# A change to a kernel

A Trainium2 kernel in raw Bass for eight cores. Each change is traced through the code before it is run; then its result is given, and at the end why.

## The inputs

From the reference program:

~~~python
kernel_name = 'mk_seq_postln_d1_jaxref_r8_890d24'
_drawn_inputs = setup_inputs
def setup_inputs(seed: int=0):
    np.random.seed(seed)
    _w = jnp.asarray
    def _L0_attn_setup():
        import jax, jax.numpy as jnp
        import numpy as np
        B, S, HID = (2, 256, 256)
        NH, D_NOPE, D_ROPE, D_Q, D_V, LORA = (16, 128, 64, 192, 128, 64)
        SCALE = D_Q ** (-0.5)
        EPS = 1e-06
        def _rms_norm(x, weight, eps=EPS):
            xf = x.astype(jnp.float32)
            var = jnp.mean(xf * xf, axis=-1, keepdims=True)
            return (weight * (xf * jax.lax.rsqrt(var + eps))).astype(x.dtype)
        def _rotate_half(x):
            half = x.shape[-1] // 2
            return jnp.concatenate([-x[..., half:], x[..., :half]], axis=-1)
        key = jax.random.key(seed)
        ks = jax.random.split(key, 5)
        return {'hidden_states': jax.random.normal(ks[0], (B, S, HID), dtype=jnp.float32), 'Wq': jax.random.normal(ks[1], (NH * D_Q, HID), dtype=jnp.float32) * 0.02, 'Wkva': jax.random.normal(ks[2], (LORA + D_ROPE, HID), dtype=jnp.float32) * 0.02, 'kv_a_norm_weight': jnp.ones((LORA,), dtype=jnp.float32), 'Wkvb': jax.random.normal(ks[3], (NH * (D_NOPE + D_V), LORA), dtype=jnp.float32) * 0.02, 'Wo': jax.random.normal(ks[4], (HID, NH * D_V), dtype=jnp.float32) * 0.02, 'cos': jnp.ones((1, D_ROPE), dtype=jnp.float32), 'sin': jnp.zeros((1, D_ROPE), dtype=jnp.float32)}
    _L0_attn_in = _L0_attn_setup()
    def _L0_ffn_setup():
        import jax, jax.numpy as jnp
        import numpy as np
        DIM_IN = 256
        DIM_HIDDEN = 1024
        key = jax.random.key(seed)
        k_x, k_g, k_u, k_d = jax.random.split(key, 4)
        s_in = 1.0 / np.sqrt(DIM_IN)
        s_hid = 1.0 / np.sqrt(DIM_HIDDEN)
        x = jax.random.normal(k_x, (4, 256, DIM_IN), dtype=jnp.float32)
        w_gate = jax.random.uniform(k_g, (DIM_HIDDEN, DIM_IN), jnp.float32, -s_in, s_in)
        w_up = jax.random.uniform(k_u, (DIM_HIDDEN, DIM_IN), jnp.float32, -s_in, s_in)
        w_down = jax.random.uniform(k_d, (DIM_IN, DIM_HIDDEN), jnp.float32, -s_hid, s_hid)
        return {'x': x, 'w_gate': w_gate, 'w_up': w_up, 'w_down': w_down}
    _L0_ffn_in = _L0_ffn_setup()
    _d = {'L0_attn_hidden_states': _L0_attn_in['hidden_states'], 'L0_attn_Wq': _L0_attn_in['Wq'], 'L0_attn_Wkva': _L0_attn_in['Wkva'], 'L0_attn_kv_a_norm_weight': _L0_attn_in['kv_a_norm_weight'], 'L0_attn_Wkvb': _L0_attn_in['Wkvb'], 'L0_attn_Wo': _L0_attn_in['Wo'], 'L0_attn_cos': _L0_attn_in['cos'], 'L0_attn_sin': _L0_attn_in['sin'], 'L0_ffn_w_gate': _L0_ffn_in['w_gate'], 'L0_ffn_w_up': _L0_ffn_in['w_up'], 'L0_ffn_w_down': _L0_ffn_in['w_down']}
    _x0 = _d['L0_attn_hidden_states']
    _d['L0_attn_hidden_states'] = jax.random.normal(jax.random.fold_in(jax.random.key(seed), 1), (8, 256, 256), dtype=_x0.dtype)
    del _x0
    return _d
def setup_inputs(seed=0):
    import zlib
    import numpy as np
    out = dict(_drawn_inputs(seed))
    spreads = {'L0_attn_kv_a_norm_weight': (1.0, 0.6),
     'L0_attn_cos': (1.0, 0.6),
     'L0_attn_sin': (0.0, 0.8)}
    factors = {'L0_attn_Wq': 8.0}
    for name, (base, spread) in spreads.items():
        noise = np.random.default_rng([zlib.crc32(name.encode()), seed]).standard_normal(out[name].shape)
        drawn = base * np.exp(spread * noise) if base else spread * noise
        out[name] = jnp.asarray(drawn.astype(out[name].dtype))
    for name, factor in factors.items():
        out[name] = (out[name] * factor).astype(out[name].dtype)
    return out
~~~

## The kernel

This version passes the check below.

~~~python
from contextlib import ExitStack
import numpy as np
import concourse.bass as bass
from concourse import mybir
from concourse.alu_op_type import AluOpType as ALU
F32 = mybir.dt.float32
F32R = mybir.dt.float32r
ACT = mybir.ActivationFunctionType
N_CORES = 8
P = 128
S, HID = 256, 256
NH, NOPE, ROPE, DV, LORA = 16, 128, 64, 128, 64
DQ = NOPE + ROPE
FF = 1024
NT = S // P
NC = HID // P
NP = NH // 2
NJ = FF // P
NL = 4
ND = 2
WF = 2 * 2 * NC * P
A_SLOTS, B_SLOTS, F_SLOTS = 4, 3, 3
PROJECTED = {NP - 2: [0], NP - 1: [1, 2, 3]}
SPLIT_IN = [[], [0], [1], [2], [3], [4], [], []]
FIRST_POOL = 5
SCALE = float(DQ) ** -0.5
RMS_EPS = 1e-6
LN_EPS = 1e-5
MASKED = -3.0e38
TOP = 3.4e38
CAUSAL = 3 * P
WA_K, WA_PE, WA = 2 * HID, 2 * HID + 2 * LORA, 2 * HID + 2 * LORA + NC * 2 * ROPE
HALF = ROPE // 2
AT_SIN, AT_NORM, LINE = ROPE, 2 * ROPE, 2 * ROPE + LORA
ROW_SAME, ROW_SWAP, ROW = LORA, LORA + ROPE, LORA + 2 * ROPE
WB_O, WB = 2 * LORA, 2 * LORA + 2 * HID
def layer(nc, xt_in, wkva, line_in, wa, wb, wff, out):
    with ExitStack() as ctx:
        def sb(name, shape, dt=F32):
            return ctx.enter_context(nc.sbuf_tensor(name, shape, dt))
        def pb(name, shape):
            return ctx.enter_context(nc.psum_tensor(name, shape, F32))
        def sem(name):
            return ctx.enter_context(nc.semaphore(name))
        warm = sb("warm", [P, S], F32R)
        ident = sb("ident", [P, P])
        mask = sb("mask", [P, 2 * P])
        ones = sb("ones", [P, P])
        line = sb("line", [1, LINE])
        row = sb("row", [P, ROW])
        cs_sq = sb("cs_sq", [1, 2 * ROPE])
        cs_prod = sb("cs_prod", [1, ROPE])
        spread = sb("spread", [P, ROW])
        k_raw, k_swap = (sb(n, [P, NT, ROPE]) for n in ("k_raw", "k_swap"))
        mhalf = sb("mhalf", [P, 2])
        wkvat = sb("wkvat", [P, NC, P])
        wa_raw = sb("wa_raw", [P, A_SLOTS, WA])
        wb_raw = sb("wb_raw", [P, B_SLOTS, WB])
        ff_raw = sb("ff_raw", [P, F_SLOTS, WF])
        a_hi, a_lo = (sb(f"a_{n}", [P, NC, NH, P], F32R) for n in ("hi", "lo"))
        b_hi, b_lo = (sb(f"b_{n}", [P, NP, HID], F32R) for n in ("hi", "lo"))
        ff_hi, ff_lo = (sb(f"ff_{n}", [P, NL + ND, WF], F32R) for n in ("hi", "lo"))
        xt = sb("xt", [P, NC, S])
        xt_hi, xt_lo = (sb(f"xt_{n}", [P, NC, S], F32R) for n in ("hi", "lo"))
        ckv = sb("ckv", [P, NT, P])
        squares = sb("squares", [P, NT, LORA])
        ssq, msq, rms = (sb(n, [P, NT]) for n in ("ssq", "msq", "rms"))
        kt = sb("kt", [P, P])
        kt_hi, kt_lo = (sb(f"kt_{n}", [P, S], F32R) for n in ("hi", "lo"))
        q0 = sb("q0", [P, 2, 2, P])
        q1_hi, q1_lo = (sb(f"q1_{n}", [P, 2, 2, P], F32R) for n in ("hi", "lo"))
        prob = sb("prob", [P, 2, 2, CAUSAL])
        nmax, rowsum, rrow = (sb(n, [P, 2, 2, NT]) for n in ("nmax", "rowsum", "rrow"))
        pt = sb("pt", [P, 2, CAUSAL])
        o_hi, o_lo = (sb(f"o_{n}", [P, NP, S], F32R) for n in ("hi", "lo"))
        res = sb("res", [P, NT, HID])
        stats = sb("stats", [P, NT, 6])
        moments = sb("moments", [P, NT, 2])
        vareps, rstd = sb("vareps", [P, NT]), sb("rstd", [P, NT])
        x1, y = sb("x1", [P, NT, HID]), sb("y", [P, NT, HID])
        x1t_hi, x1t_lo = (sb(f"x1t_{n}", [P, NC, S], F32R) for n in ("hi", "lo"))
        act_g = sb("act_g", [P, 2, S])
        h_sum = sb("h_sum", [P, 2, S])
        h_hi, h_lo = o_hi, o_lo
        q_ps = pb("q_ps", [P, 2, S])
        s_ps = [pb(f"s_ps{h}", [P, 512]) for h in range(2)]
        t_ps = [pb(f"t_ps{h}", [P, 512]) for h in range(2)]
        o_ps = pb("o_ps", [P, 2, S])
        o_bank = o_ps[:, :, :].rearrange("p h s -> p (h s)")
        early_q_ps = o_ps
        a_ps = pb("a_ps", [P, 512])
        b_ps = pb("b_ps", [P, 512])
        ckv_ps, kt_ps, spread_ps = t_ps[1], t_ps[0], b_ps
        out_ps = [a_ps, q_ps[:, :, :].rearrange("p h s -> p (h s)")]
        x1t_ps = t_ps
        gu_ps = [s_ps[0], s_ps[1], t_ps[0], t_ps[1]]
        dn_ps = [o_bank, b_ps]
        line_loaded, xt_loaded, wkva_loaded = (sem(f"{n}_loaded") for n in ("line", "xt", "wkva"))
        wa_loaded = [sem(f"wa{s}_loaded") for s in range(NP)]
        wb_loaded = [sem(f"wb{s}_loaded") for s in range(NP)]
        ff_loaded = [sem(f"ff{i}_loaded") for i in range(NL + ND)]
        stored = sem("stored")
        zeroed, ident_ready, mask_ready, mhalf_ready, warm_ready = (
            sem(f"{n}") for n in ("zeroed", "ident_ready", "mask_ready", "mhalf_ready", "warm_ready"))
        row_products, row_ready, spread_done, spread_ready, k_swapped = (
            sem(n) for n in ("row_products", "row_ready", "spread_done", "spread_ready", "k_swapped"))
        ckv_done, ckv_ready, ssq_ready, msq_ready, rms_ready, c_ready = (
            sem(n) for n in ("ckv_done", "ckv_ready", "ssq_ready", "msq_ready", "rms_ready", "c_ready"))
        kt_done, kt_hi_ready, kt_lo_ready, xt_hi_ready, xt_lo_ready = (
            sem(n) for n in ("kt_done", "kt_hi_ready", "kt_lo_ready", "xt_hi_ready", "xt_lo_ready"))
        a_done, a_hi_ready, a_lo_ready, pe_hi_ready, pe_lo_ready = (
            sem(n) for n in ("a_done", "a_hi_ready", "a_lo_ready", "pe_hi_ready", "pe_lo_ready"))
        b_done, b_hi_ready, b_lo_ready = sem("b_done"), sem("b_hi_ready"), sem("b_lo_ready")
        q_done, q_act_ready, q_lo_ready = sem("q_done"), sem("q_act_ready"), sem("q_lo_ready")
        s_done, max_ready, exp_ready, rrow_ready, prob_ready, t_done, pt_ready = (
            [sem(f"{n}{h}") for h in range(2)] for n in (
                "s_done", "max_ready", "exp_ready", "rrow_ready", "prob_ready", "t_done", "pt_ready"))
        o_done, o_hi_ready, o_lo_ready = (sem(n) for n in ("o_done", "o_hi_ready", "o_lo_ready"))
        gu_hi_ready, gu_lo_ready, dn_hi_ready, dn_lo_ready = (
            sem(n) for n in ("gu_hi_ready", "gu_lo_ready", "dn_hi_ready", "dn_lo_ready"))
        late_hi_ready, late_lo_ready = sem("late_hi_ready"), sem("late_lo_ready")
        out_done, sum_ready, stats_ready, moments_ready, vareps_ready, rstd_ready, x1_ready, y_ready = (
            sem(n) for n in ("out_done", "sum_ready", "stats_ready", "moments_ready", "vareps_ready", "rstd_ready",
                             "x1_ready", "y_ready"))
        x1t_done, x1t_hi_ready, x1t_lo_ready = sem("x1t_done"), sem("x1t_hi_ready"), sem("x1t_lo_ready")
        gu_done, tanh_ready, gated, h_ready, h_hi_ready, h_lo_ready, dn_done = (
            sem(n) for n in ("gu_done", "tanh_ready", "gated", "h_ready", "h_hi_ready", "h_lo_ready", "dn_done"))
        def a_fold(to, s):
            return to[:, :, 2 * s:2 * s + 2, 0:LORA]
        def a_rope(to, s):
            return to[:, :, 2 * s:2 * s + 2, LORA:P]
        def q_bank(s):
            return early_q_ps if s == 1 else q_ps
        def o_of_ps(s):
            return (s_ps[0] if s == NP - 2 else o_bank)[:, 0:S]
        def fold_bank(s):
            return s_ps[0] if s == 1 else a_ps
        def fold_of_ps(s):
            return fold_bank(s)[:, 0:NC * P].rearrange("p (c h l) -> p c h l", c=NC, h=2)
        def rope_of_raw(s):
            return wa_raw[:, s % A_SLOTS, WA_PE:WA].rearrange("p (c h d) -> p c h d", c=NC, h=2)
        def gu_of(parts, g, c, j):
            at = ((j % 2 * 2 + g) * NC + c) * P
            return parts[:, j // 2, at:at + P]
        def chunk_of(parts, n):
            return parts[:, n // 2, n % 2 * (WF // 2):(n % 2 + 1) * (WF // 2)]
        def raw_of(n):
            return ff_raw[:, n // 2 % F_SLOTS, n % 2 * (WF // 2):(n % 2 + 1) * (WF // 2)]
        def dn_of(parts, j):
            return parts[:, NL + j // 4, j % 4 * HID:(j % 4 + 1) * HID]
        block = ctx.enter_context(nc.Block())
        @block.sync
        def _(sp):
            def load_a(s):
                if s >= A_SLOTS:
                    sp.wait_ge(a_done, s - A_SLOTS + 1)
                    sp.wait_ge(pe_lo_ready, s - A_SLOTS + 1)
                sp.dma_start(wa_raw[:, s % A_SLOTS, :], wa[s]).then_inc(wa_loaded[s], 16)
            def load_b(s):
                if s >= B_SLOTS:
                    sp.wait_ge(b_done, s - B_SLOTS + 1)
                sp.dma_start(wb_raw[:, s % B_SLOTS, :], wb[s]).then_inc(wb_loaded[s], 16)
            def load_f(i):
                if i >= F_SLOTS:
                    sp.wait_ge(gu_lo_ready, min(2 * (i - F_SLOTS + 1), FIRST_POOL))
                if i == F_SLOTS + 2:
                    sp.wait_ge(late_lo_ready, 1)
                sp.dma_start(ff_raw[:, i % F_SLOTS, :], wff[i]).then_inc(ff_loaded[i], 16)
            sp.dma_start(wkvat[:, :, :], wkva).then_inc(wkva_loaded, 16)
            sp.dma_start(xt[:, :, :], xt_in).then_inc(xt_loaded, 16)
            for s in range(A_SLOTS):
                load_a(s)
            load_b(0)
            load_b(1)
            load_a(4)
            load_f(0)
            load_a(5)
            load_b(2)
            load_a(6)
            load_f(1)
            load_b(3)
            load_a(7)
            load_b(4)
            load_f(2)
            load_b(5)
            load_b(6)
            load_f(3)
            load_b(7)
            load_f(4)
            load_f(5)
            for t in range(NT):
                sp.wait_ge(y_ready, t + 1)
                sp.dma_start(out[t * P:(t + 1) * P, :], y[:, t, :]).then_inc(stored, 16)
            sp.wait_ge(stored, 16 * NT)
        @block.tensor
        def _(pe):
            def three(ps, w_hi, w_lo, m_hi, m_lo, start, stop):
                nc.tensor.matmul(ps, w_hi, m_hi, start=start, stop=False)
                nc.tensor.matmul(ps, w_hi, m_lo, start=False, stop=False)
                return nc.tensor.matmul(ps, w_lo, m_hi, start=False, stop=stop)
            def keep_busy(n, ps):
                for _ in range(n):
                    nc.tensor.matmul(ps[:, 0:S], warm[:, 0:P], warm[:, :], start=True, stop=True)
            def fold_a(s):
                pe.wait_ge(wa_loaded[s], 16)
                if s >= 2:
                    pe.wait_ge(a_lo_ready, 1 if s == 2 else s)
                for c in range(NC):
                    for h in range(2):
                        at = (c * 2 + h) * LORA
                        last = nc.tensor.matmul(fold_bank(s)[:, at:at + LORA],
                                                wa_raw[:, s % A_SLOTS, h * HID + c * P:h * HID + (c + 1) * P],
                                                wa_raw[:, s % A_SLOTS, WA_K + h * LORA:WA_K + (h + 1) * LORA],
                                                start=True, stop=True)
                last.then_inc(a_done, 1)
            def queries(s):
                pe.wait_ge(xt_lo_ready, 1)
                if s >= 2:
                    pe.wait_ge(q_lo_ready, 1 if s == 2 else s)
                pe.wait_ge(a_lo_ready, s + 1)
                pe.wait_ge(pe_lo_ready, s + 1)
                for h in range(2):
                    n = 2 * s + h
                    for c in range(NC):
                        last = three(q_bank(s)[:, h, :], a_hi[:, c, n, :], a_lo[:, c, n, :], xt_hi[:, c, :], xt_lo[:, c, :],
                                     c == 0, c == NC - 1)
                last.then_inc(q_done, 1)
            def scores(s):
                pe.wait_ge(q_lo_ready, s + 1)
                i = s % 2
                for h in range(2):
                    if s >= 1:
                        pe.wait_ge(max_ready[h], s)
                    nc.tensor.matmul(s_ps[h][:, 0:P], q0[:, i, h, :], kt[:, :], start=True, stop=True)
                    last = three(s_ps[h][:, P:CAUSAL], q1_hi[:, i, h, :], q1_lo[:, i, h, :], kt_hi[:, :], kt_lo[:, :],
                                 True, True)
                    last.then_inc(s_done[h], 1)
            def transposes(s):
                for h in range(2):
                    if s >= 1:
                        pe.wait_ge(pt_ready[h], s)
                    pe.wait_ge(prob_ready[h], s + 1)
                    for i in range(3):
                        last = nc.tensor.transpose(t_ps[h][:, i * P:(i + 1) * P],
                                                   prob[:, s % 2, h, i * P:(i + 1) * P], ident[:, :])
                    last.then_inc(t_done[h], 1)
            def values(s):
                for h in range(2):
                    pe.wait_ge(pt_ready[h], s + 1)
                if s == NP - 2:
                    pe.wait_ge(max_ready[0], NP)
                elif s >= 1:
                    pe.wait_ge(o_lo_ready, min(s, NP - 2))
                for k in range(NT):
                    cols = slice(0, S) if k == 0 else slice(S, CAUSAL)
                    for h in range(2):
                        last = nc.tensor.matmul(o_of_ps(s)[h * LORA:(h + 1) * LORA, k * P:S], ckv[:, k, 0:LORA],
                                                pt[:, h, cols], start=(k == 0), stop=(k == NT - 1))
                last.then_inc(o_done, 1)
            def fold_b(s):
                pe.wait_ge(wb_loaded[s], 16)
                if s >= 1:
                    pe.wait_ge(b_lo_ready, s)
                for h in range(2):
                    last = nc.tensor.matmul(b_ps[h * LORA:(h + 1) * LORA, 0:HID],
                                            wb_raw[:, s % B_SLOTS, h * LORA:(h + 1) * LORA],
                                            wb_raw[:, s % B_SLOTS, WB_O + h * HID:WB_O + (h + 1) * HID],
                                            start=True, stop=True)
                last.then_inc(b_done, 1)
            def project(pairs, tiles=range(NT)):
                for s in pairs:
                    pe.wait_ge(o_lo_ready, s + 1)
                    pe.wait_ge(b_lo_ready, s + 1)
                    for t in tiles:
                        cols = slice(t * P, (t + 1) * P)
                        last = three(out_ps[t][:, 0:HID], o_hi[:, s, cols], o_lo[:, s, cols], b_hi[:, s, :],
                                     b_lo[:, s, :], False, s == NP - 1)
                        if s == NP - 1:
                            last.then_inc(out_done, 1)
            def residual(ps, of, t):
                nc.tensor.matmul(ps[t][:, 0:HID], ident[:, :], of[:, t, :], start=True, stop=False)
            def input_residual():
                pe.wait_ge(q_lo_ready, NP)
                for t in range(NT):
                    for c in range(NC):
                        nc.tensor.matmul(out_ps[t][:, c * P:(c + 1) * P], xt[:, c, t * P:(t + 1) * P], ident[:, :],
                                         start=(c == 0), stop=False, is_transpose=True)
            def down(t, chunks):
                for j in chunks:
                    pe.wait_ge(dn_lo_ready, j // 2 + 1)
                    pe.wait_ge(h_lo_ready, j + 1)
                    cols = slice(t * P, (t + 1) * P)
                    last = three(dn_ps[t][:, 0:HID], h_hi[:, j, cols], h_lo[:, j, cols], dn_of(ff_hi, j), dn_of(ff_lo, j),
                                 False, j == NJ - 1)
                    if j == NJ - 1:
                        last.then_inc(dn_done, 1)
            pe.wait_ge(warm_ready, 1)
            keep_busy(12, t_ps[0])
            pe.wait_ge(row_ready, 1)
            nc.tensor.matmul(spread_ps[:, 0:ROW], ones[:, :], row[:, :], start=True, stop=True)\
                .then_inc(spread_done, 1)
            keep_busy(5, t_ps[0])
            pe.wait_ge(wkva_loaded, 16)
            pe.wait_ge(xt_loaded, 16)
            for t in range(NT):
                for c in range(NC):
                    last = nc.tensor.matmul(ckv_ps[:, t * P:(t + 1) * P], xt[:, c, t * P:(t + 1) * P], wkvat[:, c, :],
                                            start=(c == 0), stop=(c == NC - 1))
            last.then_inc(ckv_done, 1)
            keep_busy(5, t_ps[0])
            fold_a(0)
            fold_a(1)
            pe.wait_ge(c_ready, 1)
            pe.wait_ge(ident_ready, 1)
            for t in range(NT):
                last = nc.tensor.transpose(kt_ps[:, t * P:(t + 1) * P], ckv[:, t, :], ident[:, :])
            last.then_inc(kt_done, 1)
            queries(0)
            queries(1)
            fold_a(2)
            pe.wait_ge(kt_lo_ready, 1)
            scores(0)
            queries(2)
            fold_a(3)
            scores(1)
            fold_b(0)
            for s in range(NP):
                transposes(s)
                if s == NP - 3:
                    input_residual()
                if s + 2 < NP:
                    scores(s + 2)
                if s + 3 < NP:
                    queries(s + 3)
                if s + 4 < NP:
                    fold_a(s + 4)
                if s + 1 < NP:
                    fold_b(s + 1)
                project(PROJECTED.get(s, []), [0])
                values(s)
            project(range(4, NP), [0])
            project(range(NP), [1])
            for t in range(NT):
                if t == 1:
                    keep_busy(10, s_ps[0])
                pe.wait_ge(x1_ready, t + 1)
                for c in range(NC):
                    last = nc.tensor.transpose(x1t_ps[t][:, c * P:(c + 1) * P], x1[:, t, c * P:(c + 1) * P],
                                               ident[:, :])
                last.then_inc(x1t_done, 1)
                residual(dn_ps, x1, t)
            pe.wait_ge(x1t_hi_ready, NT)
            for j in range(NJ):
                if j < FIRST_POOL:
                    pe.wait_ge(gu_lo_ready, j + 1)
                else:
                    pe.wait_ge(late_lo_ready, j - FIRST_POOL + 1)
                if j >= len(gu_ps):
                    pe.wait_ge(h_ready, j - len(gu_ps) + 1)
                for g in range(2):
                    ps = gu_ps[j % len(gu_ps)][:, g * S:(g + 1) * S]
                    for c in range(NC):
                        nc.tensor.matmul(ps, gu_of(ff_hi, g, c, j), x1t_hi[:, c, :], start=(c == 0), stop=False)
                        nc.tensor.matmul(ps, gu_of(ff_lo, g, c, j), x1t_hi[:, c, :], start=False, stop=False)
                    if j == 0 and g == 0:
                        pe.wait_ge(x1t_lo_ready, NT)
                    for c in range(NC):
                        last = nc.tensor.matmul(ps, gu_of(ff_hi, g, c, j), x1t_lo[:, c, :], start=False,
                                                stop=(c == NC - 1))
                last.then_inc(gu_done, 1)
            down(0, range(NJ - 1))
            down(1, [0])
            down(0, [NJ - 1])
            down(1, range(1, NJ))
        @block.scalar
        def _(act):
            def copy(to, of):
                return nc.scalar.activation(to, of, ACT.Copy)
            def fold_hi(s):
                act.wait_ge(a_done, s + 1)
                copy(a_fold(a_hi, s), fold_of_ps(s)).then_inc(a_hi_ready, 1)
            def q_parts(s):
                act.wait_ge(q_done, s + 1)
                copy(q0[:, s % 2, :, :], q_bank(s)[:, :, 0:P])
                copy(q1_hi[:, s % 2, :, :], q_bank(s)[:, :, P:S]).then_inc(q_act_ready, 1)
            def exps(s, h):
                act.wait_ge(max_ready[h], s + 1)
                i = s % 2
                for t, cols in ((0, slice(0, P)), (1, slice(P, CAUSAL))):
                    last = nc.scalar.activation(prob[:, i, h, cols], prob[:, i, h, cols], ACT.Exp,
                                                bias=nmax[:, i, h, t:t + 1], scale=-1.0,
                                                accum_out=rowsum[:, i, h, t:t + 1])
                last.then_inc(exp_ready[h], 1)
            def pt_copy(s):
                act.wait_ge(t_done[0], s + 1)
                copy(pt[:, 0, :], t_ps[0][:, 0:CAUSAL]).then_inc(pt_ready[0], 1)
            def o_high(s):
                act.wait_ge(o_done, s + 1)
                copy(o_hi[:, s, :], o_of_ps(s)).then_inc(o_hi_ready, 1)
            def b_high(s):
                act.wait_ge(b_done, s + 1)
                copy(b_hi[:, s, :], b_ps[:, 0:HID]).then_inc(b_hi_ready, 1)
            def gate_up_high(j):
                act.wait_ge(ff_loaded[j // 2], 16)
                copy(chunk_of(ff_hi, j), raw_of(j)).then_inc(gu_hi_ready, 1)
            act.dma_start(line[:, :], line_in).then_inc(line_loaded, 16)
            act.wait_ge(xt_loaded, 16)
            copy(xt_hi[:, :, :], xt[:, :, :]).then_inc(xt_hi_ready, 1)
            act.wait_ge(ckv_done, 1)
            for t in range(NT):
                last = nc.scalar.activation(squares[:, t, :], ckv_ps[:, t * P:t * P + LORA], ACT.Square,
                                            accum_out=ssq[:, t:t + 1])
            last.then_inc(ssq_ready, 1)
            copy(k_raw[:, :, :], ckv_ps[:, 0:NT * P].rearrange("p (t d) -> p t d", t=NT)[:, :, LORA:P])\
                .then_inc(ckv_ready, 1)
            fold_hi(0)
            fold_hi(1)
            act.wait_ge(kt_done, 1)
            copy(kt[:, :], kt_ps[:, 0:P])
            copy(kt_hi[:, :], kt_ps[:, 0:S]).then_inc(kt_hi_ready, 1)
            q_parts(0)
            q_parts(1)
            fold_hi(2)
            for h in range(2):
                exps(0, h)
            q_parts(2)
            fold_hi(3)
            for h in range(2):
                exps(1, h)
            b_high(0)
            for s in range(NP):
                pt_copy(s)
                if s >= 1:
                    o_high(s - 1)
                for j in SPLIT_IN[s]:
                    gate_up_high(j)
                if s + 2 < NP:
                    exps(s + 2, 0)
                if s == NP - 3:
                    b_high(s + 1)
                if s + 2 < NP:
                    exps(s + 2, 1)
                if s + 3 < NP:
                    q_parts(s + 3)
                if s + 4 < NP:
                    fold_hi(s + 4)
                if s + 1 < NP and s != NP - 3:
                    b_high(s + 1)
            o_high(NP - 1)
            for t in range(NT):
                act.wait_ge(x1t_done, t + 1)
                copy(x1t_hi[:, :, t * P:(t + 1) * P], x1t_ps[t][:, 0:NC * P].rearrange("p (c s) -> p c s", c=NC))\
                    .then_inc(x1t_hi_ready, 1)
            for j in range(NJ + 1):
                if j < NJ:
                    act.wait_ge(gu_done, j + 1)
                    if j >= 2:
                        act.wait_ge(h_ready, j - 1)
                    nc.scalar.activation(act_g[:, j % 2, :], gu_ps[j % len(gu_ps)][:, 0:S], ACT.Tanh, scale=0.5)\
                        .then_inc(tanh_ready, 1)
                if j >= 1:
                    act.wait_ge(h_ready, j)
                    copy(h_hi[:, j - 1, :], h_sum[:, (j - 1) % 2, :]).then_inc(h_hi_ready, 1)
        @block.vector
        def _(dve):
            tt, stt = nc.vector.tensor_tensor, nc.vector.scalar_tensor_tensor
            def low(to, of, high):
                return tt(to, of, high.bitcast(F32), ALU.subtract)
            def fold_lo(s):
                dve.wait_ge(a_hi_ready, s + 1)
                low(a_fold(a_lo, s), fold_of_ps(s), a_fold(a_hi, s)).then_inc(a_lo_ready, 1)
            def q_low(s):
                dve.wait_ge(q_act_ready, s + 1)
                low(q1_lo[:, s % 2, :, :], q_bank(s)[:, :, P:S], q1_hi[:, s % 2, :, :]).then_inc(q_lo_ready, 1)
            def maxima(s, h):
                dve.wait_ge(s_done[h], s + 1)
                if s == 0 and h == 0:
                    dve.wait_ge(mask_ready, 1)
                i = s % 2
                for t, cols in ((0, slice(0, P)), (1, slice(P, CAUSAL))):
                    last = nc.vector.tensor_tensor_reduce(
                        out=prob[:, i, h, cols], in0=s_ps[h][:, cols], in1=mask[:, (1 - t) * P:2 * P], scale=-SCALE,
                        scalar=TOP, op0=ALU.add, op1=ALU.min, accum_out=nmax[:, i, h, t:t + 1])
                last.then_inc(max_ready[h], 1)
            def row_reciprocals(s, h):
                dve.wait_ge(exp_ready[h], s + 1)
                nc.vector.reciprocal(rrow[:, s % 2, h, :], rowsum[:, s % 2, h, :]).then_inc(rrow_ready[h], 1)
            def pt_copy(s):
                dve.wait_ge(t_done[1], s + 1)
                nc.vector.tensor_copy(pt[:, 1, :], t_ps[1][:, 0:CAUSAL]).then_inc(pt_ready[1], 1)
            def o_low(s):
                dve.wait_ge(o_hi_ready, s + 1)
                low(o_lo[:, s, :], o_of_ps(s), o_hi[:, s, :]).then_inc(o_lo_ready, 1)
            def b_low(s):
                dve.wait_ge(b_hi_ready, s + 1)
                low(b_lo[:, s, :], b_ps[:, 0:HID], b_hi[:, s, :]).then_inc(b_lo_ready, 1)
            def gate_up_low(j):
                dve.wait_ge(gu_hi_ready, j + 1)
                low(chunk_of(ff_lo, j), raw_of(j), chunk_of(ff_hi, j)).then_inc(gu_lo_ready, 1)
            def moments_of(i, ps, done, t):
                dve.wait_ge(done, t + 1)
                nc.vector.bn_stats(stats[:, t, :], ps[t][:, 0:HID]).then_inc(stats_ready, 1)
                dve.wait_ge(stats_ready, i * NT + t + 1)
                nc.vector.bn_aggr(moments[:, t, :], stats[:, t, :]).then_inc(moments_ready, 1)
                dve.wait_ge(moments_ready, i * NT + t + 1)
                nc.vector.tensor_scalar(vareps[:, t:t + 1], moments[:, t, 1:2], LN_EPS, None, ALU.add)\
                    .then_inc(vareps_ready, 1)
            def scale_to(i, ps, t, to, ready):
                dve.wait_ge(rstd_ready, i * NT + t + 1)
                nc.vector.tensor_scalar(to[:, t, :], ps[t][:, 0:HID], moments[:, t, 0:1], rstd[:, t:t + 1],
                                        ALU.subtract, ALU.mult).then_inc(ready, 1)
            nc.vector.memset(warm[:, :].bitcast(F32), 0.0).then_inc(warm_ready, 1)
            nc.vector.memset(ones[:, :], 1.0)
            nc.vector.memset(row[:, :], 0.0).then_inc(row_products, 1)
            dve.wait_ge(line_loaded, 16)
            tt(cs_sq[:, :], line[:, 0:2 * ROPE], line[:, 0:2 * ROPE], ALU.mult).then_inc(row_products, 1)
            tt(cs_prod[:, :], line[:, 0:ROPE], line[:, AT_SIN:AT_NORM], ALU.mult).then_inc(row_products, 1)
            dve.wait_ge(row_products, 3)
            nc.vector.tensor_copy(row[0:1, 0:LORA], line[:, AT_NORM:LINE])
            for k in range(2):
                at, other = k * HALF, ROPE + (1 - k) * HALF
                tt(row[0:1, ROW_SAME + at:ROW_SAME + at + HALF], cs_sq[:, at:at + HALF], cs_sq[:, other:other + HALF],
                   ALU.add)
            for k in range(2):
                last = tt(row[0:1, ROW_SWAP + k * HALF:ROW_SWAP + (k + 1) * HALF], cs_prod[:, HALF:], cs_prod[:, 0:HALF],
                          ALU.subtract)
            last.then_inc(row_ready, 1)
            dve.wait_ge(xt_hi_ready, 1)
            low(xt_lo[:, :, :], xt[:, :, :], xt_hi[:, :, :]).then_inc(xt_lo_ready, 1)
            dve.wait_ge(spread_done, 1)
            nc.vector.tensor_copy(spread[:, :], spread_ps[:, 0:ROW]).then_inc(spread_ready, 1)
            dve.wait_ge(ssq_ready, 1)
            nc.vector.tensor_scalar(msq[:, :], ssq[:, :], 1.0 / LORA, RMS_EPS, ALU.mult, ALU.add).then_inc(msq_ready, 1)
            dve.wait_ge(ckv_ready, 1)
            dve.wait_ge(spread_ready, 1)
            for k in range(2):
                swap = spread[:, ROW_SWAP:ROW_SWAP + HALF].unsqueeze(1).broadcast_to([P, NT, HALF])
                tt(k_swap[:, :, k * HALF:(k + 1) * HALF], k_raw[:, :, (1 - k) * HALF:(2 - k) * HALF], swap, ALU.mult)
            same = spread[:, ROW_SAME:ROW_SWAP].unsqueeze(1).broadcast_to([P, NT, ROPE])
            tt(ckv[:, :, LORA:P], k_raw[:, :, :], same, ALU.mult).then_inc(k_swapped, 1)
            dve.wait_ge(k_swapped, 1)
            tt(ckv[:, :, LORA:P], ckv[:, :, LORA:P], k_swap[:, :, :], ALU.add)
            dve.wait_ge(rms_ready, 1)
            for t in range(NT):
                last = stt(ckv[:, t, 0:LORA], ckv_ps[:, t * P:t * P + LORA], rms[:, t:t + 1], spread[:, 0:LORA], ALU.mult,
                           ALU.mult)
            last.then_inc(c_ready, 1)
            fold_lo(0)
            fold_lo(1)
            dve.wait_ge(kt_hi_ready, 1)
            low(kt_lo[:, :], kt_ps[:, 0:S], kt_hi[:, :]).then_inc(kt_lo_ready, 1)
            q_low(0)
            q_low(1)
            fold_lo(2)
            for h in range(2):
                maxima(0, h)
            for h in range(2):
                row_reciprocals(0, h)
            q_low(2)
            fold_lo(3)
            for h in range(2):
                maxima(1, h)
            for h in range(2):
                row_reciprocals(1, h)
            b_low(0)
            for s in range(NP):
                pt_copy(s)
                if s >= NP - 3:
                    o_low(s - 1)
                if s + 2 < NP:
                    for h in range(2):
                        maxima(s + 2, h)
                if 1 <= s < NP - 3:
                    o_low(s - 1)
                for j in SPLIT_IN[s]:
                    gate_up_low(j)
                if s + 2 < NP:
                    row_reciprocals(s + 2, 0)
                if s == NP - 3:
                    b_low(s + 1)
                if s + 2 < NP:
                    row_reciprocals(s + 2, 1)
                if s + 3 < NP:
                    q_low(s + 3)
                if s + 4 < NP:
                    fold_lo(s + 4)
                if s + 1 < NP and s != NP - 3:
                    b_low(s + 1)
            o_low(NP - 1)
            def x1t_low(t):
                cols = slice(t * P, (t + 1) * P)
                dve.wait_ge(x1t_hi_ready, t + 1)
                low(x1t_lo[:, :, cols], x1t_ps[t][:, 0:NC * P].rearrange("p (c s) -> p c s", c=NC), x1t_hi[:, :, cols])\
                    .then_inc(x1t_lo_ready, 1)
            moments_of(0, out_ps, out_done, 0)
            scale_to(0, out_ps, 0, x1, x1_ready)
            moments_of(0, out_ps, out_done, 1)
            x1t_low(0)
            scale_to(0, out_ps, 1, x1, x1_ready)
            x1t_low(1)
            def h_low(j):
                dve.wait_ge(h_hi_ready, j + 1)
                low(h_lo[:, j, :], h_sum[:, j % 2, :], h_hi[:, j, :]).then_inc(h_lo_ready, 1)
            for j in range(NJ):
                i, ps = j % 2, gu_ps[j % len(gu_ps)]
                dve.wait_ge(tanh_ready, j + 1)
                stt(act_g[:, i, :], act_g[:, i, :], 1.0, ps[:, 0:S], ALU.add, ALU.mult).then_inc(gated, 1)
                if j >= 1:
                    h_low(j - 1)
                dve.wait_ge(gated, j + 1)
                if j >= 2:
                    dve.wait_ge(h_lo_ready, j - 1)
                stt(h_sum[:, i, :], act_g[:, i, :], 0.5, ps[:, S:2 * S], ALU.mult, ALU.mult).then_inc(h_ready, 1)
            h_low(NJ - 1)
            for t in range(NT):
                moments_of(1, dn_ps, dn_done, t)
                scale_to(1, dn_ps, t, y, y_ready)
        @block.gpsimd
        def _(pool):
            def keep(to, of):
                return nc.gpsimd.tensor_scalar(to, of, 1.0, 1.0, ALU.mult, ALU.mult)
            def low(to, of, high):
                return nc.gpsimd.tensor_tensor(to, of, high.bitcast(F32), ALU.subtract)
            def rope_parts(s):
                pool.wait_ge(wa_loaded[s], 16)
                keep(a_rope(a_hi, s), rope_of_raw(s)).then_inc(pe_hi_ready, 1)
                pool.wait_ge(pe_hi_ready, s + 1)
                low(a_rope(a_lo, s), rope_of_raw(s), a_rope(a_hi, s)).then_inc(pe_lo_ready, 1)
            def normalise(s, h):
                pool.wait_ge(rrow_ready[h], s + 1)
                i = s % 2
                for t, cols in ((0, slice(0, P)), (1, slice(P, CAUSAL))):
                    last = nc.gpsimd.tensor_scalar(prob[:, i, h, cols], prob[:, i, h, cols], rrow[:, i, h, t:t + 1],
                                                   1.0, ALU.mult, ALU.mult)
                last.then_inc(prob_ready[h], 1)
            def late_parts(j):
                pool.wait_ge(ff_loaded[j // 2], 16)
                keep(chunk_of(ff_hi, j), raw_of(j)).then_inc(late_hi_ready, 1)
                pool.wait_ge(late_hi_ready, j - FIRST_POOL + 1)
                low(chunk_of(ff_lo, j), raw_of(j), chunk_of(ff_hi, j)).then_inc(late_lo_ready, 1)
            def down_parts(n):
                pool.wait_ge(ff_loaded[NL + n // 2], 16)
                keep(chunk_of(ff_hi, NJ + n), raw_of(NJ + n)).then_inc(dn_hi_ready, 1)
                pool.wait_ge(dn_hi_ready, n + 1)
                low(chunk_of(ff_lo, NJ + n), raw_of(NJ + n), chunk_of(ff_hi, NJ + n)).then_inc(dn_lo_ready, 1)
            def inverse_roots(i):
                for t in range(NT):
                    pool.wait_ge(vareps_ready, i * NT + t + 1)
                    nc.gpsimd.tensor_tensor(rstd[:, t:t + 1], vareps[:, t:t + 1], mhalf[:, t:t + 1], ALU.pow)\
                        .then_inc(rstd_ready, 1)
            nc.gpsimd.memset(ident[:, :], 0.0).then_inc(zeroed, 1)
            pool.wait_ge(zeroed, 1)
            nc.gpsimd.affine_select(out=ident[:, :], in_=ident[:, :], compare_op=ALU.not_equal, fill=1.0, base=0,
                                    pattern=[[-1, P]], channel_multiplier=1).then_inc(ident_ready, 1)
            nc.gpsimd.memset(mhalf[:, :], -0.5).then_inc(mhalf_ready, 1)
            nc.gpsimd.memset(mask[:, :], 0.0).then_inc(zeroed, 1)
            pool.wait_ge(zeroed, 2)
            nc.gpsimd.affine_select(out=mask[:, P:2 * P], in_=mask[:, P:2 * P], compare_op=ALU.is_ge, fill=MASKED,
                                    base=0, pattern=[[-1, P]], channel_multiplier=1).then_inc(mask_ready, 1)
            pool.wait_ge(msq_ready, 1)
            pool.wait_ge(mhalf_ready, 1)
            nc.gpsimd.tensor_tensor(rms[:, :], msq[:, :], mhalf[:, :], ALU.pow).then_inc(rms_ready, 1)
            rope_parts(0)
            rope_parts(1)
            rope_parts(2)
            rope_parts(3)
            for h in range(2):
                normalise(0, h)
            for s in range(NP):
                if s + 1 < NP:
                    for h in range(2):
                        normalise(s + 1, h)
                if s + 4 < NP:
                    rope_parts(s + 4)
            for j in range(FIRST_POOL, NJ - 1):
                late_parts(j)
            inverse_roots(0)
            late_parts(NJ - 1)
            for n in range(2 * ND):
                down_parts(n)
            inverse_roots(1)
def kernel(L0_attn_hidden_states, L0_attn_Wq, L0_attn_Wkva, L0_attn_kv_a_norm_weight, L0_attn_Wkvb, L0_attn_Wo,
           L0_attn_cos, L0_attn_sin, L0_ffn_w_gate, L0_ffn_w_up, L0_ffn_w_down):
    import concourse.bacc as bacc
    from concourse.bass_utils import run_bass_kernel_spmd
    def laid(a):
        return np.ascontiguousarray(a)
    xs = np.asarray(L0_attn_hidden_states)
    wq = np.asarray(L0_attn_Wq).reshape(NP, 2, DQ, HID)
    wkvb = np.asarray(L0_attn_Wkvb).reshape(NP, 2, NOPE + DV, LORA)
    wq_rope = wq[:, :, NOPE:].reshape(NP, 2, ROPE, NC, P).transpose(0, 4, 3, 1, 2)
    wa = np.concatenate([wq[:, :, :NOPE].transpose(0, 2, 1, 3).reshape(NP, P, 2 * HID),
                         wkvb[:, :, :NOPE].transpose(0, 2, 1, 3).reshape(NP, P, 2 * LORA),
                         wq_rope.reshape(NP, P, NC * 2 * ROPE)], axis=2)
    wo = np.asarray(L0_attn_Wo).reshape(HID, NP, 2, DV).transpose(1, 3, 2, 0)
    wb = np.concatenate([wkvb[:, 0, NOPE:], wkvb[:, 1, NOPE:], wo.reshape(NP, P, 2 * HID)], axis=2)
    gu = np.stack([np.asarray(w).reshape(NL, 2, P, NC, P).transpose(0, 4, 1, 3, 2)
                   for w in (L0_ffn_w_gate, L0_ffn_w_up)], axis=3).reshape(NL, P, WF)
    dn = np.asarray(L0_ffn_w_down).reshape(HID, NJ, P).transpose(1, 2, 0).reshape(ND, NJ // ND, P, HID)\
        .transpose(0, 2, 1, 3).reshape(ND, P, WF)
    wkvat = np.asarray(L0_attn_Wkva).T.reshape(NC, P, P).transpose(1, 0, 2)
    line = np.concatenate([np.asarray(L0_attn_cos), np.asarray(L0_attn_sin),
                           np.asarray(L0_attn_kv_a_norm_weight).reshape(1, LORA)], axis=1)
    shared = {"wkva": wkvat, "line": line, "wa": wa, "wb": wb, "wff": np.concatenate([gu, dn], axis=0)}
    cores = []
    for b in range(N_CORES):
        own = {"xt": xs[b].reshape(S, NC, P).transpose(2, 1, 0)}
        cores.append({f"{name}_dram": laid(a) for name, a in {**own, **shared}.items()})
    nc = bacc.Bacc("TRN2", target_bir_lowering=False)
    args = [nc.dram_tensor(name, a.shape, F32, kind="ExternalInput").ap() for name, a in cores[0].items()]
    out = nc.dram_tensor("out_dram", (S, HID), F32, kind="ExternalOutput").ap()
    layer(nc, *args, out)
    results = run_bass_kernel_spmd(nc, cores, core_ids=list(range(N_CORES))).results
    return np.stack([r["out_dram"] for r in results])
~~~

## The check

Each version is built for the chip and then run in the instruction-level simulator with its race detector on. The run must end, and the outputs must be finite and agree with the reference within bounds. A version can fail by a data race, a semaphore race, a deadlock, NaN or inf, wrong values, a read of memory that it has not written, or a refusal by the build. The simulator fills memory that was never written with NaN and refuses most reads of bytes that still belong to an earlier tile. The race detector takes semaphore waits and drains, with what follows from them, as order. Queue order serves between TensorE's matmuls and transposes, except in the row-tile case below; on another engine it does not order a compute instruction's write after an earlier compute instruction's read, whatever the distance. It also counts as data races, when nothing orders them, two engines on one PSUM bank and 32-partition quadrant, reads included; two matmuls from different row tiles of one tiling mode into one bank and quadrant; and two Pool instructions in which different Q7 cores both read or both write the same 16 partitions, the cores being counted from each operand's start partition. A wait on an engine's compute instruction covers its earlier compute instructions. Most reads of SBUF or PSUM bytes last written under another tensor's name are refused, padding included.

## Change 1, to the kernel above

~~~diff
--- before.py
+++ after.py
@@ -23,6 +23,7 @@
 PROJECTED = {NP - 2: [0], NP - 1: [1, 2, 3]}
 SPLIT_IN = [[], [0], [1], [2], [3], [4], [], []]
 FIRST_POOL = 5
+BY_TOKENS = 2
 SCALE = float(DQ) ** -0.5
 RMS_EPS = 1e-6
 LN_EPS = 1e-5
@@ -80,7 +81,7 @@
         x1, y = sb("x1", [P, NT, HID]), sb("y", [P, NT, HID])
         x1t_hi, x1t_lo = (sb(f"x1t_{n}", [P, NC, S], F32R) for n in ("hi", "lo"))
         act_g = sb("act_g", [P, 2, S])
-        h_sum = sb("h_sum", [P, 2, S])
+        h_sum = sb("h_sum", [P, BY_TOKENS + 2, S])
         h_hi, h_lo = o_hi, o_lo
         q_ps = pb("q_ps", [P, 2, S])
         s_ps = [pb(f"s_ps{h}", [P, 512]) for h in range(2)]
@@ -95,6 +96,7 @@
         x1t_ps = t_ps
         gu_ps = [s_ps[0], s_ps[1], t_ps[0], t_ps[1]]
         dn_ps = [o_bank, b_ps]
+        ht_ps = a_ps
         line_loaded, xt_loaded, wkva_loaded = (sem(f"{n}_loaded") for n in ("line", "xt", "wkva"))
         wa_loaded = [sem(f"wa{s}_loaded") for s in range(NP)]
         wb_loaded = [sem(f"wb{s}_loaded") for s in range(NP)]
@@ -119,6 +121,7 @@
         gu_hi_ready, gu_lo_ready, dn_hi_ready, dn_lo_ready = (
             sem(n) for n in ("gu_hi_ready", "gu_lo_ready", "dn_hi_ready", "dn_lo_ready"))
         late_hi_ready, late_lo_ready = sem("late_hi_ready"), sem("late_lo_ready")
+        ht_done, ht_hi_ready, ht_lo_ready = sem("ht_done"), sem("ht_hi_ready"), sem("ht_lo_ready")
         out_done, sum_ready, stats_ready, moments_ready, vareps_ready, rstd_ready, x1_ready, y_ready = (
             sem(n) for n in ("out_done", "sum_ready", "stats_ready", "moments_ready", "vareps_ready", "rstd_ready",
                              "x1_ready", "y_ready"))
@@ -142,6 +145,10 @@
         def gu_of(parts, g, c, j):
             at = ((j % 2 * 2 + g) * NC + c) * P
             return parts[:, j // 2, at:at + P]
+        def pair_of(parts, g, c):
+            return parts[:, 0, :].rearrange("p (j g c f) -> p g c j f", j=2, g=2, c=NC)[:, g, c, :, :]
+        def h_slot(j):
+            return j if j < BY_TOKENS else BY_TOKENS + j % 2
         def chunk_of(parts, n):
             return parts[:, n // 2, n % 2 * (WF // 2):(n % 2 + 1) * (WF // 2)]
         def raw_of(n):
@@ -288,7 +295,10 @@
             def down(t, chunks):
                 for j in chunks:
                     pe.wait_ge(dn_lo_ready, j // 2 + 1)
-                    pe.wait_ge(h_lo_ready, j + 1)
+                    if j < BY_TOKENS:
+                        pe.wait_ge(ht_lo_ready, j + 1)
+                    else:
+                        pe.wait_ge(h_lo_ready, j - BY_TOKENS + 1)
                     cols = slice(t * P, (t + 1) * P)
                     last = three(dn_ps[t][:, 0:HID], h_hi[:, j, cols], h_lo[:, j, cols], dn_of(ff_hi, j), dn_of(ff_lo, j),
                                  False, j == NJ - 1)
@@ -307,8 +317,9 @@
                     last = nc.tensor.matmul(ckv_ps[:, t * P:(t + 1) * P], xt[:, c, t * P:(t + 1) * P], wkvat[:, c, :],
                                             start=(c == 0), stop=(c == NC - 1))
             last.then_inc(ckv_done, 1)
+            keep_busy(9, t_ps[0])
+            fold_a(0)
             keep_busy(5, t_ps[0])
-            fold_a(0)
             fold_a(1)
             pe.wait_ge(c_ready, 1)
             pe.wait_ge(ident_ready, 1)
@@ -340,17 +351,29 @@
                 values(s)
             project(range(4, NP), [0])
             project(range(NP), [1])
-            for t in range(NT):
-                if t == 1:
-                    keep_busy(10, s_ps[0])
+            def turn(t):
                 pe.wait_ge(x1_ready, t + 1)
                 for c in range(NC):
                     last = nc.tensor.transpose(x1t_ps[t][:, c * P:(c + 1) * P], x1[:, t, c * P:(c + 1) * P],
                                                ident[:, :])
                 last.then_inc(x1t_done, 1)
                 residual(dn_ps, x1, t)
-            pe.wait_ge(x1t_hi_ready, NT)
-            for j in range(NJ):
+            def gate_up_tokens(t):
+                pe.wait_ge(gu_lo_ready, BY_TOKENS)
+                pe.wait_ge(x1t_hi_ready, t + 1)
+                tok = slice(t * P, (t + 1) * P)
+                for g in range(2):
+                    ps = gu_ps[t][:, g * S:(g + 1) * S]
+                    for c in range(NC):
+                        nc.tensor.matmul(ps, x1t_hi[:, c, tok], pair_of(ff_hi, g, c), start=(c == 0), stop=False)
+                        nc.tensor.matmul(ps, x1t_hi[:, c, tok], pair_of(ff_lo, g, c), start=False, stop=False)
+                    if g == 0:
+                        pe.wait_ge(x1t_lo_ready, t + 1)
+                    for c in range(NC):
+                        last = nc.tensor.matmul(ps, x1t_lo[:, c, tok], pair_of(ff_hi, g, c), start=False,
+                                                stop=(c == NC - 1))
+                last.then_inc(gu_done, 1)
+            def gate_up(j):
                 if j < FIRST_POOL:
                     pe.wait_ge(gu_lo_ready, j + 1)
                 else:
@@ -360,14 +383,27 @@
                 for g in range(2):
                     ps = gu_ps[j % len(gu_ps)][:, g * S:(g + 1) * S]
                     for c in range(NC):
-                        nc.tensor.matmul(ps, gu_of(ff_hi, g, c, j), x1t_hi[:, c, :], start=(c == 0), stop=False)
-                        nc.tensor.matmul(ps, gu_of(ff_lo, g, c, j), x1t_hi[:, c, :], start=False, stop=False)
-                    if j == 0 and g == 0:
-                        pe.wait_ge(x1t_lo_ready, NT)
-                    for c in range(NC):
-                        last = nc.tensor.matmul(ps, gu_of(ff_hi, g, c, j), x1t_lo[:, c, :], start=False,
-                                                stop=(c == NC - 1))
+                        last = three(ps, gu_of(ff_hi, g, c, j), gu_of(ff_lo, g, c, j), x1t_hi[:, c, :], x1t_lo[:, c, :],
+                                     c == 0, c == NC - 1)
                 last.then_inc(gu_done, 1)
+            def turn_back():
+                pe.wait_ge(h_ready, BY_TOKENS)
+                for j in range(BY_TOKENS):
+                    for t in range(NT):
+                        last = nc.tensor.transpose(ht_ps[:, j * S + t * P:j * S + (t + 1) * P],
+                                                   h_sum[:, t, j * P:(j + 1) * P], ident[:, :])
+                last.then_inc(ht_done, 1)
+            turn(0)
+            keep_busy(3, s_ps[0])
+            gate_up_tokens(0)
+            turn(1)
+            keep_busy(3, t_ps[0])
+            gate_up_tokens(1)
+            gate_up(2)
+            gate_up(3)
+            turn_back()
+            for j in range(4, NJ):
+                gate_up(j)
             down(0, range(NJ - 1))
             down(1, [0])
             down(0, [NJ - 1])
@@ -458,9 +494,13 @@
                         act.wait_ge(h_ready, j - 1)
                     nc.scalar.activation(act_g[:, j % 2, :], gu_ps[j % len(gu_ps)][:, 0:S], ACT.Tanh, scale=0.5)\
                         .then_inc(tanh_ready, 1)
-                if j >= 1:
+                if j - 1 >= BY_TOKENS:
                     act.wait_ge(h_ready, j)
-                    copy(h_hi[:, j - 1, :], h_sum[:, (j - 1) % 2, :]).then_inc(h_hi_ready, 1)
+                    copy(h_hi[:, j - 1, :], h_sum[:, h_slot(j - 1), :]).then_inc(h_hi_ready, 1)
+                if j == 3:
+                    act.wait_ge(ht_done, 1)
+                    for k in range(BY_TOKENS):
+                        copy(h_hi[:, k, :], ht_ps[:, k * S:(k + 1) * S]).then_inc(ht_hi_ready, 1)
         @block.vector
         def _(dve):
             tt, stt = nc.vector.tensor_tensor, nc.vector.scalar_tensor_tensor
@@ -599,18 +639,25 @@
             scale_to(0, out_ps, 1, x1, x1_ready)
             x1t_low(1)
             def h_low(j):
-                dve.wait_ge(h_hi_ready, j + 1)
-                low(h_lo[:, j, :], h_sum[:, j % 2, :], h_hi[:, j, :]).then_inc(h_lo_ready, 1)
+                dve.wait_ge(h_hi_ready, j - BY_TOKENS + 1)
+                low(h_lo[:, j, :], h_sum[:, h_slot(j), :], h_hi[:, j, :]).then_inc(h_lo_ready, 1)
+            def ht_low(j):
+                dve.wait_ge(ht_hi_ready, j + 1)
+                low(h_lo[:, j, :], ht_ps[:, j * S:(j + 1) * S], h_hi[:, j, :]).then_inc(ht_lo_ready, 1)
             for j in range(NJ):
                 i, ps = j % 2, gu_ps[j % len(gu_ps)]
                 dve.wait_ge(tanh_ready, j + 1)
                 stt(act_g[:, i, :], act_g[:, i, :], 1.0, ps[:, 0:S], ALU.add, ALU.mult).then_inc(gated, 1)
-                if j >= 1:
+                if j - 1 >= BY_TOKENS:
                     h_low(j - 1)
                 dve.wait_ge(gated, j + 1)
-                if j >= 2:
-                    dve.wait_ge(h_lo_ready, j - 1)
-                stt(h_sum[:, i, :], act_g[:, i, :], 0.5, ps[:, S:2 * S], ALU.mult, ALU.mult).then_inc(h_ready, 1)
+                if j - 2 >= BY_TOKENS:
+                    dve.wait_ge(h_lo_ready, j - 1 - BY_TOKENS)
+                stt(h_sum[:, h_slot(j), :], act_g[:, i, :], 0.5, ps[:, S:2 * S], ALU.mult, ALU.mult)\
+                    .then_inc(h_ready, 1)
+                if j == 3:
+                    for k in range(BY_TOKENS):
+                        ht_low(k)
             h_low(NJ - 1)
             for t in range(NT):
                 moments_of(1, dn_ps, dn_done, t)
~~~

### Trace

1. The hunks, in order.
 - `BY_TOKENS = 2` is new.
 - `h_sum` grows from [P,2,S] to [P,4,S], 2 KiB more per partition.
 - `ht_ps = a_ps` gives the bank of `out_ps[0]` a new name. Semaphores `ht_done`, `ht_hi_ready`, `ht_lo_ready` are added, as are `pair_of` and `h_slot`.
 - `down` waits on `ht_lo_ready` for j 0 and 1, and on `h_lo_ready` at j-1 for later chunks.
 - The early `keep_busy` calls around `fold_a(0)` become 9 and 5.
 - The tail of the TensorE program becomes `turn`, `gate_up_tokens`, `gate_up` and `turn_back`.
 - ScalarE skips the h copies for chunks 0 and 1 and copies both from `ht_ps` in trip 3.
 - VectorE uses `h_slot`, shifted counts, and `ht_low(0)`, `ht_low(1)` at the end of trip 3.

2. Does space suffice? Summing the printed tensors per partition gives about 199,400 bytes with the larger `h_sum`: among them ff_hi/lo 49,152, a_hi/lo 32,768, b and o 16,384 each, wa_raw 14,336, ff_raw 12,288. The Trainium skill puts usable space at about 208 KiB, 212,992 bytes, so some 13 KiB stays free. PSUM gains no tensor.

3. Early `keep_busy(9, t_ps[0])`: it writes bank `t_ps[0]`, while the ckv results sit in `t_ps[1]`. The first reader of `t_ps[0]` data follows `kt_done`, which comes later on the same engine. Nothing is harmed.

4. `pair_of`: `parts[:, 0, :]` is 1024 wide, split as j=2, g=2, c=2, f=128. `gu_of` uses offset ((j%2*2+g)*NC+c)*P, the same nesting. The moving operand is [P,2,128], 256 columns, against a 256-column output; its partitions step once in dim 0. Whether the builder wants equal rank is not visible; the element counts agree. The stationary `x1t_hi[:, c, tok]` has 128 columns. Output rows are tokens, columns j*128+f.

5. Banks in the tail. `keep_busy(3, s_ps[0])` after `turn(0)`: the last readers of `s_ps[0]` are `o_high(6)` and `o_low(6)`, and `project` waited on `o_lo_ready` up to 8. `keep_busy(3, t_ps[0])` after `turn(1)` overwrites the x1 transpose of tile 0. Could ScalarE or VectorE still be reading it? `gate_up_tokens(0)` has already executed `pe.wait_ge(x1t_lo_ready, t + 1)` with value 1, and `x1t_low(0)` itself followed the ScalarE copy. Those reads are over.

6. Accumulation in `gate_up_tokens(0)`: g=0 starts at c=0, adds eleven further products... counted properly, four high-input products and two low-input ones, six in all, with one start. The g=1 start clears the bank's bits only after g=0 is complete, so no partial sum is lost. `gate_up(2)` goes to `t_ps[0]` and `gate_up(3)` to `t_ps[1]`; `x1t_lo_ready` 2 was awaited in `gate_up_tokens(1)`, which covers both the full-width `x1t_lo` and the reads of `t_ps[1]`.

7. Deadlock check. VectorE after `scale_to(0)` runs `moments_of` for tile 1, which needs `out_done` 2 from `project`, before the tail. Then `x1t_low(0)` needs `x1t_hi_ready` 1, from `turn(0)`. TensorE waits for `x1t_lo_ready` 1 and proceeds to `turn(1)`, whose `x1_ready` 2 follows. No cycle.
 Trips: ScalarE j=0 and 1 do the tanh on token tiles. j=2 waits `h_ready` 1. j=3 waits `gu_done` 4 and `h_ready` 2, then `h_ready` 3, copies chunk 2 (`h_hi_ready` 1), then awaits `ht_done`. TensorE's `turn_back` needs only `h_ready` 2. VectorE trip 3 takes `h_low(2)` at `h_hi_ready` 1, sets `h_ready` 4, and then needs `ht_hi_ready`. All are supplied. Trip 4 waits `h_lo_ready` 1 before reusing slot 2. At j=7 the wait is 4, meaning chunks 2 to 5, and slot 3 last held chunk 5. Counts agree.

8. `turn_back` data: slots 0 and 1 of `h_sum` are token tiles. Block j of tile t goes to column j*256+t*128 of `ht_ps`, so `ht_ps[:, k*S:(k+1)*S]` is chunk k, features by tokens. The largest column is 512, exactly one bank. Slots 0 and 1 are never rewritten. The previous readers of `a_ps` were `bn_stats` and `scale_to(0)` of tile 0; TensorE waited `x1_ready` 1. The targets `h_hi[:, 0..1]` alias `o_hi`, last read by TensorE in `project`, which precedes `ht_done`.

9. Reads of `ht_ps` by two engines. ScalarE: `for k in range(BY_TOKENS): copy(h_hi[:, k, :], ht_ps[:, k * S:(k + 1) * S]).then_inc(ht_hi_ready, 1)`. VectorE: `dve.wait_ge(ht_hi_ready, j + 1)`, then `low(..., ht_ps[:, j * S:(j + 1) * S], ...)`. Question: does anything put the ScalarE copy of k=1 in order with `ht_low(0)`? `ht_low(0)` waits for the value 1, which the k=0 copy alone supplies. The k=1 copy then reads columns 256 to 511 of the same 2 KiB bank, on all 128 partitions, while `ht_low(0)` reads columns 0 to 255.

10. Search for another edge: VectorE's other waits before `ht_low(0)` are `tanh_ready` 4, `h_hi_ready` 1 and `gated` 4, all signalled by instructions ahead of the k=1 copy. ScalarE waits on nothing between its two copies, so it is not held behind VectorE either. The pair stays unordered. The Trainium skill states that two engines on one bank and quadrant collide even when both read and even at disjoint columns. Other ScalarE-to-VectorE handoffs here differ: `q_parts` signals once after both of its copies, and x1t uses one bank per tile.

11. Might durations keep them apart? After `h_hi_ready` 1, ScalarE still has two copies to do while VectorE has `h_low(2)` and the final `stt` of trip 3, so actual overlap is a close thing. Order by semaphores is what the check counts, and there is none.

12. Remaining: `down` waits `ht_lo_ready` 2 for j=1 and `h_lo_ready` 6 for j=7; six increments come from `h_low(2)` to `h_low(7)`. Correct.

13. Weighing: layout, counts, space and progress hold up. One fault remains: the ScalarE copy of chunk 1 and `ht_low(0)` sit unordered in bank `a_ps`. The forecast is a data race, a PSUM bank conflict between ScalarE and VectorE; the rank of the moving operand is a minor uncertainty.

Verdict before the run: it fails with a data race (chance of passing: 6 in 100).

### Result

The version failed with a data race.

~~~text
PsumBankConflict: PSUM bank conflict (core 0): DVE READ(a_ps) and the earlier Activation READ(a_ps) both use PSUM bank 6, partitions 0-31, and nothing orders them: the earlier instruction is Activation instruction #101 and engine DVE is only synchronized with Activation instructions through #100.
Prior Instruction I-1039 : ACT Activation out=[dt.float32r@o_hi_set+256:[[2048, 128], [1, 256]]] in=[dt.float32@a_ps_set+256:[[512, 128], [1, 256]], 0, 1, 0] func=ActivationFunctionType.Copy  update:S[ht_hi_ready]++1
Current Instruction I-1304 : DVE TensorTensor wait:S[ht_hi_ready]>=1 out=[dt.float32r@o_lo_set:[[2048, 128], [1, 256]]] in=[dt.float32@a_ps_set:[[512, 128], [1, 256]], dt.float32@o_hi_set:[[2048, 128], [1, 256]]] op=AluOpType.subtract  update:S[ht_lo_ready]++1
~~~

## Trying a fix

Steps 9 and 10 found this fault. Activation instruction #101 is the ScalarE copy of k=1, reading `a_ps_set+256` with `ht_hi_ready`++1; I-1304 is `ht_low(0)`, whose `ht_hi_ready`>=1 reaches only #100, the k=0 copy. `ht_low(0)` has to wait for both copies: `BY_TOKENS` counts.

~~~diff
--- before.py
+++ after.py
@@ -643,5 +643,5 @@
                 low(h_lo[:, j, :], h_sum[:, h_slot(j), :], h_hi[:, j, :]).then_inc(h_lo_ready, 1)
             def ht_low(j):
-                dve.wait_ge(ht_hi_ready, j + 1)
+                dve.wait_ge(ht_hi_ready, BY_TOKENS)
                 low(h_lo[:, j, :], ht_ps[:, j * S:(j + 1) * S], h_hi[:, j, :]).then_inc(ht_lo_ready, 1)
             for j in range(NJ):
~~~

With `ht_hi_ready` at 2 awaited, both ScalarE reads of `a_ps` precede either VectorE read. The two copies follow each other on ScalarE with no wait between them, so no deadlock arises, and the total of 2 equals `BY_TOKENS`. ScalarE reads `a_ps` no more afterwards. The remaining risk is a fault that the first one hid, such as the later tail counts or a bank shared in `gate_up`; those counts traced clean. Chance of passing: 87 in 100.

The patched version passed the check.

The run confirms that waiting for both increments orders `ht_low(0)` behind the ScalarE copy of chunk 1, and the check reports no second fault behind it; the patched version was not run on a chip. This cures the fault and keeps the whole change. It gives up only the overlap of that copy with `ht_low(0)`, which one shared bank does not allow. `ht_low(1)` waited for 2 already. No other place needs mending.

## Why change 1 failed

The rule that decides it, in the message and in the Trainium skill's PSUM page: two engines may not access one bank and quadrant together, reads and disjoint columns included. Before the change, ScalarE's copy to `h_hi` and `h_low` both read `h_sum` in SBUF, where this bank rule does not apply, so a count that covered only one chunk was enough.

On a chip, by that page, ScalarE read against VectorE read raised the collision on every execute and mostly gave wrong data when the accesses overlapped; whether these two overlap is not run.

The trace in hindsight. Step 9 decided it. Step 10 is false in a detail: "`gated` 4, all signalled by instructions ahead of the k=1 copy"; `gated` is incremented by VectorE's own `stt`, so it gives no order with that copy, and the conclusion stays. Step 6's "eleven further products" was corrected there: six products per `g`. Recounting step 2 gives 199,376 bytes, which agrees with its rounded total. Step 4's doubt about operand rank is settled for the builder: the failing version was built and ran, and the patched version keeps `pair_of` and passed. Step 11's timing was a guess and was not relied on.

To carry over. When a stage moves from SBUF into one PSUM bank and one engine hands it on in pieces, check that each later access of the first engine to the same bank and quadrant, reads at other columns included, is ordered against the second engine's access: either the count that the second engine awaits covers it, or the first engine waits for the second before it.
